# A change to a kernel

A Trainium2 kernel in raw Bass. Each change is traced through the code before it is run; then its result is given, and at the end why.

## The inputs

From the reference program:

~~~python
kernel_name = 'mk_recurrent_d4_jaxref_r8_f5cb34'
~~~

The reference program's inputs, by name, type and shape:

~~~text
L0_attn_X: float32 [2, 1024, 128]
L0_attn_Wq: float32 [2048, 128]
L0_attn_Wk: float32 [2048, 128]
L0_attn_Wv: float32 [2048, 128]
L0_attn_Wo: float32 [128, 2048]
L0_attn_lambda_q1: float32 [8, 128]
L0_attn_lambda_k1: float32 [8, 128]
L0_attn_lambda_q2: float32 [8, 128]
L0_attn_lambda_k2: float32 [8, 128]
L0_attn_rms_scale: float32 [256]
L0_ffn_w1_w: float32 [512, 128]
L0_ffn_w1_s: float32 [512]
L0_ffn_w2_w: float32 [512, 128]
L0_ffn_w2_s: float32 [512]
L0_ffn_h1_w: float32 [512, 512]
L0_ffn_h1_s: float32 [512]
L0_ffn_h2_w: float32 [512, 512]
L0_ffn_h2_s: float32 [512]
L0_ffn_w3_w: float32 [128, 512]
L0_ffn_w3_s: float32 [128]
L1_attn_W_qkv: float32 [384, 128]
L1_attn_W_o: float32 [128, 128]
L1_ffn_gate_w: float32 [8, 128]
L1_ffn_expert_w1: float32 [8, 128, 256]
L1_ffn_expert_w2: float32 [8, 256, 128]
L1_ffn_ln_gamma: float32 [128]
L1_ffn_ln_beta: float32 [128]
L2_attn_attn_circuit_params: float32 [16, 8]
L2_attn_ffn_circuit_params: float32 [16]
L2_attn_w1: float32 [512, 16]
L2_attn_b1: float32 [512]
L2_attn_w2: float32 [128, 512]
L2_attn_b2: float32 [128]
L2_attn_gamma1: float32 [128]
L2_attn_beta1: float32 [128]
L2_attn_gamma2: float32 [128]
L2_attn_beta2: float32 [128]
L2_ffn_gate_w: float32 [16, 128]
L2_ffn_Wg: float32 [16, 512, 128]
L2_ffn_Wu: float32 [16, 512, 128]
L2_ffn_Wd: float32 [16, 128, 512]
L2_ffn_Sg: float32 [256, 128]
L2_ffn_Su: float32 [256, 128]
L2_ffn_Sd: float32 [128, 256]
L3_attn_W1: float32 [128, 384]
L3_attn_b1: float32 [384]
L3_attn_W2: float32 [128, 128]
L3_attn_b2: float32 [128]
L3_ffn_kernel: float32 [128, 128]
L3_ffn_bias: float32 [128]
L3_ffn_a: float32 [128, 16]
L3_ffn_b: float32 [16, 128]
~~~

## The kernel

This version passes the check below. Parts that the changes do not touch are left out, as marked.

~~~python
import math
from contextlib import ExitStack
import numpy as np
import concourse.bass as bass
from concourse import mybir
F32 = mybir.dt.float32
F32R = mybir.dt.float32r
BF16 = mybir.dt.bfloat16
U32 = mybir.dt.uint32
I32 = mybir.dt.int32
ALU = mybir.AluOpType
ACT = mybir.ActivationFunctionType
AX = mybir.AxisListType
ADD, SUB, MUL, MAX, MIN = ALU.add, ALU.subtract, ALU.mult, ALU.max, ALU.min
T = 2048
NT = 16
# ... lines 17 to 23 left out
class Prog:
# ... lines 25 to 39 left out
    def dma(self, e, fn, *after):
        t = Tok("dma")
        mine = self.dmas[e]
        prev = [mine[-self.NDMA]] if len(mine) >= self.NDMA else []
        mine.append(t)
        self.q[e].append((fn, self._flat(after) + self.floor[e] + prev, t, True))
        self.floor[e] = []
        for d in self.q[e][-1][1]:
            d.used = True
        return t
# ... lines 50 to 100 left out
        self.free = []
# ... lines 102 to 105 left out
    def next(self):
        s = self.slots[self.n % len(self.slots)]
        self.n += 1
        return s
def f(ap):
    return ap.bitcast(F32)
# ... lines 112 to 139 left out
def build(nc, A, out, dbg=None):
    P = Prog()
    ctx = ExitStack()
    with ctx:
        uses = {}
        def sb(name, shape, dt=F32, where=None):
            uses[name] = uses.get(name, 0) + 1
            if uses[name] > 1:
                name = f"{name}_{uses[name]}"
            return (where or ctx).enter_context(nc.sbuf_tensor(name, shape, dt))
# ... lines 150 to 152 left out
        off, _ = make_consts()
# ... lines 154 to 156 left out
        X = sb("X", [128, NT, 128])
        t_x = P.dma("sp", lambda e: e.dma_start(X[:, :, :], A["L0_attn_X"].rearrange("b (n p) d -> p (b n) d", p=128)))
        def cst(k, rows=slice(0, 128)):
            return C[rows, off[k][0]:off[k][1]]
# ... lines 161 to 166 left out
        XN = sb("XN", [128, NT, 128])
        XNT = sb("XNT", [128, T])
        G = sb("G", [128, NT, 128])
        st = sb("st", [128, NT, 6])
        sm = sb("sm", [128, 8, NT])
        def dve(fn, *after):
            return P.op("dve", fn, *after)
# ... lines 174 to 179 left out
        def copy(e, o, i, *after):
            if e == "act":
                return P.op("act", lambda g: g.activation(o, i, ACT.Copy), *after)
            return P.op(e, lambda g: g.tensor_copy(o, i), *after)
        def tt(e, o, a, b, op, *after):
            return P.op(e, lambda g: g.tensor_tensor(o, a, b, op), *after)
        def ts(e, o, a, s1, s2, op0, op1, *after):
            if s2 is None:
                return P.op(e, lambda g: g.tensor_scalar(o, a, s1, None, op0), *after)
            return P.op(e, lambda g: g.tensor_scalar(o, a, s1, s2, op0, op1), *after)
# ... lines 190 to 192 left out
        def fn(o, i, func, scale, bias, *after):
            return P.op("act", lambda g: g.activation(o, i, func, scale=scale, bias=bias), *after)
        def mm(o, l, r, start, stop, *after, skip=False):
            return P.op("pe", lambda g: g.matmul(o, l, r, start=start, stop=stop, skip_group_check=skip), *after)
        def tr(o, i, *after):
            n = i.shape[0]
            return P.op("pe", lambda g: g.transpose(o, i, ident[0:n, 0:n]), *after)
# ... lines 200 to 234 left out
        def layer0():
            with ExitStack() as L:
                H, S2 = 8, 1.0 / math.sqrt(128)
# ... lines 238 to 247 left out
                tn = norm(X, XN, t_x)
# ... lines 249 to 268 left out
        def attn0(K, H, S2, LI, xh, xl, xt, nlam, t_lam, ST):
# ... lines 270 to 276 left out
            E = [XNT[:, :].rearrange("p (j c) -> p j c", j=2), G[:, :, :].rearrange("p (j n) d -> p j (n d)", j=2)]
# ... lines 278 to 282 left out
            sc = sb("sc", [128, 12, 8], F32, K)
            nm, ss = sb("nm", [128, 2, 8], F32, K), sb("ss", [128, 2, 2, 8], F32, K)
            o_init = [xt]
            S = [Slot(bank(0, 2)), Slot(bank(2, 2))]
# ... lines 287 to 370 left out
            def scores(g, half, beside):
# ... lines 372 to 384 left out
                x = act(lambda e: e.activation(es.ap, s.ap, ACT.Exp, bias=nm[:, half, i:i + 1], scale=1.0,
                                               accum_out=ss[:, par, half, i:i + 1]), m, es.free)
# ... lines 387 to 404 left out
            def turn(g, g4):
                d, t0 = ds[g]
# ... lines 407 to 498 left out
            for g in range(NG + 8):
                u, i = divmod(g, 8)
                live, mid, tail = g < NG, 0 <= g - 1 < NG, 0 <= g - 2 < NG
                beside = [lambda p=p: aside(g, p) for p in (0, 2)]
# ... lines 503 to 545 left out
        def ffn0(K, xh, xl, ST):
# ... lines 547 to 553 left out
            def col(name, n):
                v = sb("c" + name, [128, n], F32, K)
                return v, P.dma("sp", lambda e: e.dma_start(v[:, :], A[name].rearrange("(c p) -> p c", p=128),
# ... lines 557 to 559 left out
            (g1h, g1l), t3 = wload("g1", [128, 4, 512], A["h1T"].rearrange("(c p) n -> p c n", p=128))
            (g2h, g2l), t4 = wload("g2", [128, 4, 512], A["h2T"].rearrange("(c p) n -> p c n", p=128))
            (w3h, w3l), t5 = wload("w3", [128, 4, 128], A["w3T"].rearrange("(c p) n -> p c n", p=128))
            s1, d1 = col("L0_ffn_w1_s", 4)
            s2, d2 = col("L0_ffn_w2_s", 4)
# ... lines 565 to 570 left out
            R = Ring([bank(i) for i in range(8)])
# ... lines 572 to 574 left out
            for c in range(4):
# ... lines 576 to 578 left out
                def put(j, m, src_t, tm):
                    h_, l_ = hb[b][j]
                    a = copy("pool", h_[:, m, :], tm.ap, src_t, hfree[b][j])
                    bb = tt("dve", l_[:, m, :], tm.ap, f(h_[:, m, :]), SUB, a)
                    tm.free = [bb]
                    tk[j].extend([a, bb])
                for m in range(4):
                    ms = slice(128 * m, 128 * m + 128)
                    pa, pb_ = R.next(), R.next()
# ... lines 588 to 590 left out
                    s_ = fn(tm.ap, pa.ap, ACT.Silu, s1[:, m:m + 1], 0.0, a, d1, tm.free)
                    pa.free = [s_]
                    v = stt(tm.ap, pb_.ap, s2[:, m:m + 1], tm.ap, MUL, MUL, bb, s_, d2)
                    pb_.free = [v]
                    put(0, m, v, tm)
                for j, (gh, gl), sv, dd, tw in ((0, (g1h, g1l), s3, d3, t3), (1, (g2h, g2l), s4, d4, t4)):
                    hh, hl = hb[b][j]
                    for m in range(4):
                        ms = slice(128 * m, 128 * m + 128)
                        pa = R.next()
# ... lines 601 to 604 left out
                        s_ = fn(tm.ap, pa.ap, ACT.Gelu, sv[:, m:m + 1], 0.0, a, dd, tm.free)
# ... lines 606 to 609 left out
                pa = R.next()
# ... lines 611 to 614 left out
                g_ = gt.next()
                s_ = fn(g_.ap, pa.ap, ACT.Silu, s5[:, 0:1], 0.0, a, d5, g_.free)
                pa.free = [s_]
                p_ = tt("dve", ST[:, cs], ST[:, cs], g_.ap, MUL, s_)
                g_.free = [p_]
                pb_ = R.next()
                for j in range(4):
                    t = tr(pb_.ap[:, 128 * j:128 * j + 128], ST[:, 512 * c + 128 * j:512 * c + 128 * j + 128], p_, pb_.free if j == 0 else None)
                r = tt("dve", X[:, 4 * c:4 * c + 4, :], X[:, 4 * c:4 * c + 4, :], pb_.ap.rearrange("p (j d) -> p j d", j=4), ADD, t)
                pb_.free = [r]
        def bc(ap, shape):
            return ap.unsqueeze(ap.ndim).to_broadcast(shape)
        def load(tile, src, *after, slow=False):
            return P.dma("sp", lambda e: e.dma_start(tile, src, allow_slow_non_contiguous=slow), *after)
# ... lines 629 to 631 left out
        def prep(K, xh, xl):
            tn = norm(X, XN, t_x)
            xt, xf = [], []
            def sink(c, ps, t):
                cs = slice(512 * c, 512 * c + 512)
                w = copy("act", XNT[:, cs], ps, t)
                if xh is None:
                    xf.append(w)
                    return [w]
                a = copy("act", xh[:, cs], ps, t)
                b = tt("dve", xl[:, cs], XNT[:, cs], f(xh[:, cs]), SUB, a, w)
                xt.extend([a, b])
                xf.append(w)
                return [w, a]
            to_T(XN, tn, (0, 1, 2, 3), sink)
            return xt, xf, tn
        def layer_norm(src, dst, gam, bet, *after):
            a = norm(src, dst, *after)
            g = bc(gam[0], [128, 128, NT]).rearrange("p d n -> p n d")
            b = bc(bet[0], [128, 128, NT]).rearrange("p d n -> p n d")
            c = tt("dve", dst, dst, g, MUL, a, gam[1])
            return tt("dve", dst, dst, b, ADD, c, bet[1])
        def wsplit2(K, name, shape, src, eng="pool"):
# ... lines 655 to 658 left out
            b = tt(eng, lo[:], raw[:], f(hi[:]), SUB, a)
            return hi, lo, [a, b]
        def ffn1(xh, xl, xt, xf):
            with ExitStack() as K:
                gw = sb("gw", [128, 8], F32, K)
                t_g = load(gw[:, :], A["gate1T"])
# ... lines 665 to 667 left out
                lg, pr, oh, cd = [sb(n, [128, NT, 8], F32, K) for n in ("lg", "pr", "oh", "cd")]
# ... lines 669 to 679 left out
                ps = bank(4)[:, 0:128].rearrange("p (n e) -> p n e", e=8)
                for i in range(NT):
                    t = mm(ps[:, i, :], XNT[:, 128 * i:128 * i + 128], gw[:, :], True, True, xf, t_g)
                a = dve(lambda g: g.tensor_reduce(v[:, 0, :], ps, AX.X, MAX), t)
                a = tt("dve", lg[:], ps, bc(v[:, 0, :], [128, NT, 8]), SUB, a)
                a = fn(lg[:], lg[:], ACT.Exp, 1.0, 0.0, a)
                a = dve(lambda g: g.tensor_reduce(v[:, 1, :], lg[:], AX.X, ADD), a)
                a = dve(lambda g: g.reciprocal(v[:, 1, :], v[:, 1, :]), a)
                a = tt("dve", pr[:], lg[:], bc(v[:, 1, :], [128, NT, 8]), MUL, a)
                a = dve(lambda g: g.tensor_reduce(v[:, 2, :], pr[:], AX.X, MAX), a)
                b = ts("dve", v[:, 3, :], v[:, 2, :], 1e-8, None, ADD, None, a)
                b = dve(lambda g: g.reciprocal(v[:, 3, :], v[:, 3, :]), b)
                t_val = tt("dve", v[:, 4, :], v[:, 2, :], v[:, 3, :], MUL, b)
                a = tt("dve", cd[:], pr[:], bc(v[:, 2, :], [128, NT, 8]), ALU.is_equal, a)
                pf = bc(cst("pref"), [128, 8, NT]).rearrange("p e n -> p n e")
                a = tt("dve", cd[:], cd[:], pf, MUL, a)
                a = dve(lambda g: g.tensor_reduce(v[:, 5, :], cd[:], AX.X, MAX), a)
                a = tt("dve", oh[:], cd[:], bc(v[:, 5, :], [128, NT, 8]), ALU.is_equal, a)
                tb = Ring([bank(5), bank(6)])
                t_oh = []
                for c in range(4):
                    s = tb.next()
                    for j in range(4):
                        t = tr(s.ap[0:8, 128 * j:128 * j + 128], oh[:, 4 * c + j, :], a, s.free if j == 0 else None)
# ... lines 704 to 711 left out
                def wload(e):
# ... lines 713 to 716 left out
                    for raw, h_, l_ in ((w1r, w1h, w1l), (w2r, w2h, w2l)):
                        a = copy("pool", h_[:, i], raw[:, i], d)
                        r += [a, tt("pool", l_[:, i], raw[:, i], f(h_[:, i]), SUB, a)]
# ... lines 720 to 722 left out
                def choose(e, c):
# ... lines 724 to 726 left out
                    t = mm(s.ap, selb[:, 128 * e:128 * e + 128], ohT[:, cs], True, True, t_s, t_oh, s.free)
# ... lines 728 to 733 left out
                for e in range(8):
                    i = e % 2
                    for c in range(4):
# ... lines 737 to 741 left out
                        for m in range(2):
# ... lines 743 to 746 left out
                            g_ = fn(tm.ap, s.ap, ACT.Gelu, 1.0, 0.0, t, tm.free)
                            s.free = [g_]
                            hb = hh.next()
                            h_, l_ = hb.ap[0][:, :], hb.ap[1][:, :]
                            a = copy("act", h_, tm.ap, g_, hb.free)
                            b = tt("dve", l_, tm.ap, f(h_), SUB, a)
                            tm.free = [b]
                            pend.append((e, c, m, hb, [a, b]))
                            if len(pend) > 3:
                                down1(pend.pop(0), w2h, w2l, wts, wfree)
                    mfree[i] = t
                while pend:
                    last = down1(pend.pop(0), w2h, w2l, wts, wfree)
# ... lines 760 to 762 left out
                for c in range(4):
                    s = tb.next()
                    for j in range(4):
                        n = 4 * c + j
                        t = tr(s.ap[:, 128 * j:128 * j + 128], YS[:, 128 * n:128 * n + 128], t_y, mfree, BC.slots[0].free, BC.slots[1].free)
                    r_all.append(tt("dve", YT[:, 4 * c:4 * c + 4, :], s.ap.rearrange("p (j d) -> p j d", j=4),
                                    bc(v[:, 4, 4 * c:4 * c + 4], [128, 4, 128]), MUL, t, t_val))
                a = layer_norm(YT[:, :, :], YT[:, :, :], gam, bet, r_all)
                fn(G[:, :, :], YT[:, :, :], ACT.Silu, 1.0, 0.0, a)
# ... lines 772 to 781 left out
        def attn_weights(K, E, kind):
# ... lines 783 to 789 left out
            early = sb("early", [128, 1408], F32, E)
            R, WV, zr, b1r = early[:, 0:384], early[:, 384:512], early[:, 512:1024], early[:, 1024:1408]
            t_w = load(R, A["WqkvT"] if kind == 1 else A["L3_attn_W1"])
            t_wo = load(WO[:, :], A["W1oT"] if kind == 1 else A["L3_attn_W2"])
            if kind == 1:
                part = lambda w: R[:, 128 * w:128 * w + 128].rearrange("p (h d) -> p h d", h=16)
            else:
                part = lambda w: R[:, :].rearrange("p (h t d) -> p t h d", h=16, t=3)[:, w]
            t_z = pool(lambda g: g.memset(zr[:, :], 0.0))
            t_w4 = []
            t_wv = copy("pool", WV[:, :].rearrange("p (h d) -> p h d", h=16), part(2), t_w)
            for w in range(2):
                z8 = zr[:, 0:128].rearrange("p (h d) -> p h d", d=8)
                for g4 in range(3):
                    a = copy("pool", W4h[:, w, :, g4, :], part(w), t_w)
                    t_w4 += [a, tt("pool", W4l[:, w, :, g4, :], part(w), f(W4h[:, w, :, g4, :]), SUB, a)]
                t_w4 += [copy("pool", W4h[:, w, :, 3, :], z8, t_z), copy("pool", W4l[:, w, :, 3, :], z8, t_z)]
            m3 = cst("m3")
# ... lines 808 to 810 left out
            if kind == 3:
# ... lines 812 to 814 left out
                a = [load(bq[32 * hh + 8 * g3:32 * hh + 8 * g3 + 8, w, :], b1v[w, hh], a, slow=True)
                     for w in range(2) for g3 in range(3) for hh in range(4)]
            t_b = [ts("pool", bm[:, w, :], bq[:, w, :], m3[:, w:w + 1], None, MUL, None, a) for w in range(2)]
            t_id = copy("pool", identb[:, :], ident)
            if kind == 1:
                t_mk = copy("pool", mk[:, :], cst("band"))
            else:
                t_mk = [copy("pool", mk[:, 0:128], cst("caus")), copy("pool", mk[:, 128:256], cst("causT"))]
            va = VA[:, 0:NT * 144].rearrange("p (n h c) -> p n h c", n=NT, c=9)
            t_1 = [pool(lambda g: g.memset(va[:, :, :, 8:9], 1.0)), pool(lambda g: g.memset(VA[:, NT * 144:], 0.0))]
            def values(xf):
                t_v = []
                for c in range(4):
                    B = bank(4 + c)
                    for j in range(4):
                        n = 4 * c + j
                        t = mm(B[:, 128 * j:128 * j + 128], XNT[:, 128 * n:128 * n + 128], WV[:, :], True, True, xf, t_wv)
                    o = va[:, 4 * c:4 * c + 4, :, 0:8]
                    i4 = B.rearrange("p (n h d) -> p n h d", n=4, h=16)
# ... lines 834 to 841 left out
        def attn_small(kind, xh, xl, xt, xf, weights):
            W4h, W4l, t_w4, WO, t_wo, b2r, t_b2, bq, bm, t_b, identb, t_id, mk, t_mk, VA, t_1 = weights
            with ExitStack() as K:
                m3 = cst("m3")
# ... lines 846 to 849 left out
                QH = [[Slot(sb(f"QH{i}", [128, 1024], F32R, K)) for i in range(4)] for _ in range(3)]
                t_z = dve(lambda g: g.memset(scratch[:, 0:512], 0.0))
                def clear(n, engines):
                    for s in QH[n]:
                        s.free = [copy(e, s.ap[:, 512 * c:512 * c + 512], scratch[:, 0:512], t_z) for c, e in enumerate(engines)]
# ... lines 855 to 868 left out
                MM = [XNT[:, 1024 * i:1024 * i + 1024].rearrange("p (i c) -> p i c", i=8) for i in range(2)]
                t_mm = [dve(lambda g: g.memset(XNT[:, :], 0.0))]
# ... lines 871 to 876 left out
                def project(n, w, ck, MI=MI):
# ... lines 878 to 883 left out
                    e1 = fn(h_.ap, MI.ap, ACT.Identity, m3[:, w:w + 1], bm[:, w, q:q + 1], t, t_b, h_.free)
                    MI.free = [e1]
                    if w:
                        ks = KS[n % 3]
                        e2 = stt(ks.ap[:, o], MI.ap, bq[:, w, q:q + 1], f(h_.ap), ADD, SUB, e1, ks.free)
                        MI.free.append(e2)
                        k_t.setdefault(n, []).append(e2)
                    else:
                        e3 = stt(h_.ap, MI.ap, bq[:, w, q:q + 1], f(h_.ap), ADD, SUB, e1)
# ... lines 893 to 899 left out
                def rows(x):
# ... lines 901 to 905 left out
                    def reduce(o, i, t):
                        return dve(lambda g: g.tensor_reduce(o, i, AX.X, MAX, negate=True), t, t_mm, mm_free[n % 2])
                    if kind == 3:
# ... lines 909 to 915 left out
                        for i, c0, c1, first in parts:
                            def step(i=i, c0=c0, c1=c1, first=first):
                                b_ = RS.next()
                                wd = max(c1 - c0, 256)
                                t = mm(b_.ap[:, 0:wd], s.ap[:, 128 * i:128 * i + 128], ks.ap[:, c0:c0 + wd], True, first, after, b_.free)
                                if not first:
                                    t = mm(b_.ap[:, c1 - c0 - 128:c1 - c0], identb[:, :], mk[:, 0:128], False, True, t_id, t_mk)
# ... lines 923 to 930 left out
                    else:
                        for i2 in range(4):
                            def step(i2=i2):
                                b_ = RS.next()
                                for i in (2 * i2, 2 * i2 + 1):
                                    r = rng(i)
                                    o = b_.ap[:, 256 * (i % 2):256 * (i % 2) + 256]
                                    mm(o, s.ap[:, 128 * i:128 * i + 128], ks.ap[:, r:r + 256], True, False, after, b_.free)
                                    u = r - 128 * i + 128
                                    t = mm(o, identb[:, :], mk[:, u:u + 256], False, True, t_id, t_mk)
# ... lines 941 to 945 left out
                def maxima(n, c):
                    for j in range(4):
                        t = tr(MI.ap[:, 128 * j:128 * j + 128], MM[n % 2][:, 4 * c + j, :], mt[n], MI.free if j == 0 else None)
# ... lines 949 to 958 left out
                def cols(x):
# ... lines 960 to 965 left out
                    if kind == 3:
# ... lines 967 to 974 left out
                        for j, q0, q1 in parts:
                            def step(j=j, q0=q0, q1=q1):
# ... lines 977 to 980 left out
                                t = mm(c.ap[:, 0:wd], ks.ap[:, 128 * j:128 * j + 128], s.ap[:, q1 - wd:q1], True, not diag, after, c.free)
                                if diag:
                                    t = mm(c.ap[:, b0:b0 + 128], identb[:, :], mk[:, 128:256], False, True)
                                c.free = [fn(et.ap[:, j, q0:q1], c.ap[:, b0:wd], ACT.Exp, scale, 0.0, t, et.free)]
# ... lines 985 to 988 left out
                    else:
                        for j2 in range(4):
                            def step(j2=j2):
                                c = CS.next()
                                for j in (2 * j2, 2 * j2 + 1):
                                    r = rng(j)
                                    o = c.ap[:, 256 * (j % 2):256 * (j % 2) + 256]
                                    mm(o, ks.ap[:, 128 * j:128 * j + 128], s.ap[:, r:r + 256], True, False, after, c.free)
                                    u = r - 128 * j + 128
                                    t = mm(o, identb[:, :], mk[:, u:u + 256], False, True)
                                c.free = [fn(et.ap[:, 2 * j2:2 * j2 + 2, :].rearrange("p a c -> p (a c)"), c.ap, ACT.Exp, scale, 0.0, t, et.free)]
# ... lines 1000 to 1054 left out
                def give_out():
                    x, s, a = out_q.pop(0)
                    n, hh = divmod(x, 4)
                    b, q = quads[n]
                    for j in range(4):
                        t = tr(MI.ap[:, 128 * j:128 * j + 128], s.ap[:, 128 * j:128 * j + 128], a, MI.free if j == 0 else None)
                    s.free = [t]
                    v4 = MI.ap.rearrange("p (h i c) -> p h i c", h=2, c=32)
                    r = dve(lambda g: g.reciprocal(rc[:, :, :], v4[:, :, :, 8:9].rearrange("p h i c -> p h (i c)")), t)
                    MI.free = []
                    for k_ in range(2):
                        h = 4 * q + hh - 1 + k_
                        MI.free.append(tt("dve", AO[:, 8 * b:8 * b + 8, 8 * h:8 * h + 8], v4[:, k_, :, 0:8], bc(rc[:, k_, :], [128, 8, 8]), MUL, r))
                    ao.extend(MI.free)
                for i, (w, ck) in enumerate(((1, 0), (0, 0), (1, 1), (0, 1))):
                    project(0, w, ck, SB[i])
                clear(1, ("dve", "act"))
                for x in range(NH + 8):
# ... lines 1073 to 1089 left out
                    for k_ in range(14):
# ... lines 1091 to 1096 left out
                        if k_ % 3 == 1 and misc:
                            misc.pop(0)()
                    if hh == 3 and x < NH:
                        rows_end[n] = mt[n][-1]
                while out_q:
# ... lines 1102 to 1110 left out
                for c in range(4):
                    s = rg.next()
                    for j in range(4):
                        t = tr(s.ap[:, 128 * j:128 * j + 128], AO[:, where[4 * c + j], :], ao, s.free if j == 0 else None)
# ... lines 1115 to 1118 left out
                    for j in range(4):
                        t = mm(s.ap[:, 128 * j:128 * j + 128], at.ap[:, 128 * j:128 * j + 128], WO[:, :], True, True, a, t_wo, s.free if j == 0 else None)
# ... lines 1121 to 1123 left out
                    g_ = G[:, 4 * c:4 * c + 4, :]
                    if kind == 3:
                        a = tt("dve", o, sv, bc(b2r, [128, 128, 4]).rearrange("p d j -> p j d"), ADD, t, t_b2, xd[-2:-1])
                        s.free = [a]
                        a = tt("dve", o, o, g_, MUL, a)
                    else:
                        a = tt("dve", o, sv, g_, MUL, t, xd[-2:-1])
                        s.free = [a]
                    xd.append(tt("dve", X[:, 4 * c:4 * c + 4, :], X[:, 4 * c:4 * c + 4, :], o, ADD, a))
            P.barrier()
        def layer1():
            with ExitStack() as K:
                xh, xl = sb("xh", [128, T], F32R, K), sb("xl", [128, T], F32R, K)
                with ExitStack() as E:
                    weights, values = attn_weights(K, E, 1)
                    xt, xf, _ = prep(K, xh, xl)
                    values(xf)
                    ffn1(xh, xl, xt, xf)
                attn_small(1, xh, xl, xt, xf, weights)
        def ffn3(xf):
            with ExitStack() as K:
# ... lines 1145 to 1151 left out
                B = bank(0)
                a = dve(lambda g: g.tensor_reduce(s8[:, 0:1], kw[:, :], AX.X, MAX, apply_absolute_value=True), t1)
                a = tr(B[0:1, 0:128], s8[:, 0:1], a)
                a = dve(lambda g: g.tensor_reduce(row[0:1, 0:1], B[0:1, 0:128], AX.X, MAX), a)
                a = mm(B[:, 128:129], cst("ones")[0:1, :], row[0:1, 0:1], True, True, a)
                a = ts("dve", s8[:, 1:2], B[:, 128:129], 1.0 / 7.0, None, MUL, None, a)
                b = dve(lambda g: g.reciprocal(s8[:, 2:3], s8[:, 1:2]), a)
                b = ts("dve", kw[:, :], kw[:, :], s8[:, 2:3], RND, MUL, ADD, b)
                b = ts("dve", kw[:, :], kw[:, :], -RND, 7.0, ADD, MIN, b)
                b = ts("dve", kw[:, :], kw[:, :], -8.0, s8[:, 1:2], MAX, MUL, b)
                a = mm(bank(5)[:, 0:128], la[:, :], lb[:, :], True, True, t2, t3)
                t_k = tt("dve", kw[:, :], kw[:, :], bank(5)[:, 0:128], ADD, a, b)
                R = Ring([bank(i) for i in range(1, 5)])
                for c in range(4):
                    s = R.next()
                    for j in range(4):
                        n = 4 * c + j
                        t = mm(s.ap[:, 128 * j:128 * j + 128], XNT[:, 128 * n:128 * n + 128], kw[:, :], True, True, t_k, xf, s.free if j == 0 else None)
                    g_ = G[:, 4 * c:4 * c + 4, :]
                    a = tt("dve", g_, s.ap.rearrange("p (j d) -> p j d", j=4), bc(bias, [128, 128, 4]).rearrange("p d j -> p j d"), ADD, t, tb)
                    s.free = [a]
                    fn(g_, g_, ACT.Silu, 1.0, 0.0, a)
            P.barrier()
        def layer3():
            with ExitStack() as K:
                xh, xl = sb("xh", [128, T], F32R, K), sb("xl", [128, T], F32R, K)
                with ExitStack() as E:
                    weights, values = attn_weights(K, E, 3)
                    xt, xf, _ = prep(K, xh, xl)
                    values(xf)
                    ffn3(xf)
                attn_small(3, xh, xl, xt, xf, weights)
        def cosine(v, k, n, half_pi, *after):
            c1 = float(np.float32(6.28125))
            c2 = float(np.float32(2 * math.pi - 6.28125))
            a = ts("dve", k, v, 1.0 / (2 * math.pi), 0.25, MUL, ADD, *after)
            a = ts("dve", k, k, RND, -RND, ADD, ADD, a)
            b = stt(v, k, -c1, v, MUL, ADD, a)
# ... lines 1190 to 1196 stand in the diff
                gb = [bcast_rows(L, "L2_attn_" + n, 128) for n in ("gamma1", "beta1", "gamma2", "beta2")]
                w1 = sb("l2w1", [16, 512], F32, L)
                w2 = sb("l2w2", [128, 4, 128], F32, L)
                b1, b2 = sb("l2b1", [128, 4], F32, L), sb("l2b2", [128, 1], F32, L)
                tw = [load(w1[:, :], A["l2w1T"]), load(w2[:, :, :], A["l2w2T"].rearrange("(c p) n -> p c n", p=128)),
                      load(b1[:, :], A["L2_attn_b1"].rearrange("(c p) -> p c", p=128), slow=True),
                      load(b2[:, :], A["L2_attn_b2"].rearrange("(c p) -> p c", p=128), slow=True)]
                X1 = sb("X1", [128, NT, 128], F32, L)
                k = sb("kk", [128, T], F32, L)
                c = S[:, :, :].rearrange("p n d -> p (n d)")
                a = copy("pool", S[:, :, :], XN[:, :, :], tn)
# ... lines 1208 to 1220 stand in the diff
                yT = Ring([sb(f"yT{i}", [128, 512], F32, L)[:, :] for i in range(2)])
                hf = None
                last = []
                hold = {"hf": None}
                steps = []
                for cc in range(4):
                    st_ = {}
                    def first(cc=cc, st_=st_):
                        s = R.next()
                        for j in range(4):
                            t = tr(s.ap[0:16, 128 * j:128 * j + 128], q[:, 4 * cc + j, :], a, s.free if j == 0 else None)
# ... lines 1232 to 1234 left out
                    def up(m, cc=cc, st_=st_):
                        s = R.next()
                        t = mm(s.ap, w1[:, 128 * m:128 * m + 128], qT[:, 512 * cc:512 * cc + 512], True, True, st_["z"], tw, s.free)
                        s.free = [fn(hT[0][:, m, :], s.ap, ACT.Relu, 1.0, b1[:, m:m + 1], t, hold["hf"])]
                        st_["h"] += s.free
                    def down(m, st_=st_):
                        if m == 0:
                            st_["s"] = R.next()
                        s = st_["s"]
                        t = mm(s.ap, w2[:, m, :], hT[0][:, m, :], m == 0, m == 3, st_["h"], s.free if m == 0 else None)
# ... lines 1245 to 1248 left out
                        st_["r"] = fn(y.ap, s.ap, ACT.Identity, 1.0, b2[:, 0:1], t, y.free)
                        s.free = [st_["r"]]
                        st_["y"] = y
                    def add(cc=cc, st_=st_):
                        s = R.next()
                        y = st_["y"]
                        for j in range(4):
                            t = tr(s.ap[:, 128 * j:128 * j + 128], y.ap[:, 128 * j:128 * j + 128], st_["r"], s.free if j == 0 else None)
# ... lines 1257 to 1262 left out
            return steps, lambda: layer_norm(X1[:, :, :], S[:, :, :], gb[2], gb[3], last)
        def ranks(psum, m_b, beforeb, onesb, *after):
            mm(psum.rearrange("p t e -> p (t e)"), beforeb, m_b.rearrange("p t e -> p (t e)"), True, True, *after)
            for t0 in range(NT - 1):
                n = NT - 1 - t0
                src = bc(m_b[:, t0, :], [128, 16, n]).rearrange("p e n -> p n e")
                t = mm(psum[:, t0 + 1:, :], onesb, src, False, True, skip=True)
            return t
        def ffn2(S, xf, tn):
            E = 16
            xd = nc.dram_tensor("xn_rows", [T, 128], F32, kind="Internal").ap()
            yd = nc.dram_tensor("y_rows", [T, 128], F32, kind="Internal").ap()
            t_xd = P.dma("sp", lambda e: e.dma_start(xd.rearrange("(n p) d -> p n d", p=128), XN[:, :, :]), tn)
            with ExitStack() as K:
                R = Ring([bank(i) for i in (3, 4, 5, 6, 7)])
                sg, su, sd = sb("sgw", [128, 256], F32, K), sb("suw", [128, 256], F32, K), sb("sdw", [128, 2, 128], F32, K)
                t_s = [load(sg[:, :], A["SgT"]), load(su[:, :], A["SuT"]), load(sd[:, :, :], A["SdT"].rearrange("(c p) d -> p c d", p=128))]
                hb = Ring([sb(f"shb{i}", [128, 2, 512], F32, K) for i in range(2)])
                z = sb("z", [128, NT, 128], F32, K)
                a = pool(lambda g: g.memset(z[:, :, :], 0.0))
                t_yd = P.dma("sp", lambda e: e.dma_start(yd.rearrange("(n p) d -> p n d", p=128), z[:, :, :]), a)
                gw = sb("gw2", [128, 16], F32, K)
                t_g = load(gw[:, :], A["gate2T"])
                SC = sb("SC", [128, NT, 16], F32, K)
# ... lines 1287 to 1301 stand in the diff
                    def up(m):
                        if m == 0:
                            st_["b"] = hb.next()
                        h_ = st_["b"]
                        ms = slice(128 * m, 128 * m + 128)
                        s1, s2 = R.next(), R.next()
                        t1 = mm(s1.ap, sg[:, ms], XNT[:, cs], True, True, t_s, s1.free)
                        t2 = mm(s2.ap, su[:, ms], XNT[:, cs], True, True, s2.free)
                        g_ = fn(h_.ap[:, m, :], s1.ap, ACT.Gelu, 1.0, 0.0, t1, h_.free)
                        u = tt("dve", h_.ap[:, m, :], s2.ap, h_.ap[:, m, :], MUL, g_, t2)
                        s1.free, s2.free = [g_], [u]
                        st_["h"].append(u)
                    def down():
                        s, h_ = R.next(), st_["b"]
                        for j in range(4):
                            for m in range(2):
                                t = mm(s.ap[:, 128 * j:128 * j + 128], h_.ap[:, m, 128 * j:128 * j + 128], sd[:, m, :], m == 0, m == 1,
                                       st_["h"], s.free if j + m == 0 else None)
# ... lines 1320 to 1349 stand in the diff
                thr = f(cur[:, :])
                g1 = dve(lambda g: g.tensor_scalar(gt, s2f, thr, 0.0, ALU.is_gt, ADD, accum_out=cnt[:, 0:1]), b)
                g2 = ts("dve", eq, s2f, thr, None, ALU.is_equal, None, b)
                t = mm(B1[:, 0:1], cst("same_e"), cnt[:, 0:1], True, True, g1)
                need = ts("dve", cnt[:, 1:2], B1[:, 0:1], -1.0, 256.0, MUL, ADD, t)
                bb_, ob_ = sb("beforeb", [128, 128], BF16, K), sb("onesb", [128, 128], BF16, K)
                t_bo = [copy("dve", bb_[:, :], cst("before")), copy("dve", ob_[:, :], cst("ones"))]
                mb = sb("mb", [128, NT, 16], BF16, K)
                RK = sb("RK", [128, NT, 16], F32, K)
                def back(src, *after):
                    for j in range(2):
                        t = tr(B[:, 128 * j:128 * j + 128], src[:, j, :], *after)
                    return t
                t = back(EQ, g2)
                m1 = copy("dve", mb[:, :, :].rearrange("p t e -> p (t e)"), B[:, 0:256], t)
                r3 = bank(2)[:, 0:256].rearrange("p (t e) -> p t e", e=16)
                t = ranks(r3, mb[:, :, :], bb_[:, :], ob_[:, :], m1, t_bo)
                a = copy("dve", RK[:, :, :], r3, t)
                rkf = RK[:, :, :].rearrange("p (j i) e -> p j (i e)", j=2)
                for j in range(2):
                    t = tr(B[:, 256 + 128 * j:384 + 128 * j], rkf[:, j, :], a)
                rk2 = RK2[:, :, :].rearrange("p j t -> p (j t)")
                a = ts("dve", rk2, B[:, 256:512], cnt[:, 1:2], None, ALU.is_lt, None, t, need)
                a = tt("dve", rk2, rk2, eq, MUL, a)
                a = tt("dve", gt, gt, rk2, ADD, a)
                t = back(GT, a)
                SEL = sb("SEL", [128, NT, 16], F32, K)
                sv = B[:, 0:256].rearrange("p (t e) -> p t e", e=16)
# ... lines 1378 to 1380 left out
                a = stt(RK[:], r3, -999.0, SEL[:], ADD, MUL, t)
                t_rk = ts("dve", RK[:], RK[:], 999.0, None, ADD, None, a)
                R5 = sb("R5", [128, NT, 16, 5], BF16, K)
                lo_ = sb("slo", [128, NT, 16], F32, K)
                r5 = [copy("dve", R5[:, :, :, 0], cst("tokp").unsqueeze(2).to_broadcast([128, 16, 16])),
                      copy("dve", R5[:, :, :, 1], bc(cst("tokt"), [128, 16, 16]))]
                a = copy("dve", R5[:, :, :, 2], SC[:], t_sc)
                a = tt("dve", lo_[:], SC[:], R5[:, :, :, 2], SUB, a)
                a = copy("dve", R5[:, :, :, 3], lo_[:], a)
                a = tt("dve", lo_[:], lo_[:], R5[:, :, :, 3], SUB, a)
                r5.append(copy("dve", R5[:, :, :, 4], lo_[:], a))
                iob = sb("iob", [128, 256], BF16, K)
                t_io = copy("dve", iob[:, :], cst("iota"))
                OH = Ring([sb(f"OH{i}", [128, NT, 256], BF16, K) for i in range(2)])
                SP_ = Ring([bank(2), bank(3)])
                for s, o_ in zip((SP_.slots[0], SP_.slots[1]), (None, R.slots[0])):
                    s.free = [t_rk, o_.free if o_ else None]
                IX, WT = sb("IX", [128, 32], U32, K), sb("WT", [128, 32], F32, K)
# ... lines 1399 to 1402 left out
                HT = Ring([sb(f"HT{i}", [128, 4, 256], F32, K) for i in range(2)])
                EO = Ring([sb(f"EO{i}", [128, 2, 128], F32, K) for i in range(2)])
                GU = Ring([bank(4), bank(5), bank(6)])
                TBk = Slot(bank(7))
                for s, o_ in zip(GU.slots + [TBk], R.slots[1:]):
                    s.free = list(o_.free)
                OUTB = Slot(bank(0))
                OUTB.free = [t_rk]
                wfree = [None] * 3
                wt = {}
                def wload(e):
# ... lines 1414 to 1424 stand in the diff
                            t = mm(s.ap[:, 5 * hf:5 * hf + 5], oh.ap[:, t0, 128 * hf:128 * hf + 128], R5[:, t0, e, :], t0 == 0, t0 == NT - 1,
                                   o_t[t0], r5, s.free if hf + t0 == 0 else None)
                    oh.free = [t]
                    w = s5.next()
                    a = copy("act", w.ap[:, :, :], s.ap[:, 0:10].rearrange("p (h c) -> p h c", h=2), t, w.free)
                    s.free = [a]
                    ix = tt("dve", IX[:, 2 * e:2 * e + 2], w.ap[:, :, 0], w.ap[:, :, 1], ADD, a)
                    b = tt("dve", WT[:, 2 * e:2 * e + 2], w.ap[:, :, 3], w.ap[:, :, 4], ADD, a)
                    b = tt("dve", WT[:, 2 * e:2 * e + 2], WT[:, 2 * e:2 * e + 2], w.ap[:, :, 2], ADD, b)
                    w.free = [b]
                    xg = XG.next()
                    gts = [P.dma("pool", lambda g, hf=hf: g.indirect_dma_start(
                        xg.ap[:, hf, :], None, xd[:, :], bass.IndirectOffsetOnAxis(ap=IX[:, 2 * e + hf:2 * e + hf + 1], axis=0)),
                        ix, t_xd, xg.free) for hf in range(2)]
                    return xg, gts, b
                chain = [t_yd]
                def expert(e, xg, gts, w_t):
                    i = e % 3
                    for hf in range(2):
                        t = tr(TBk.ap[:, 128 * hf:128 * hf + 128], xg.ap[:, hf, :], gts, TBk.free)
                    xg.free = [t]
                    xt_ = XT_.next()
                    a = copy("act", xt_.ap, TBk.ap[:, 0:256], t, xt_.free)
                    TBk.free = [a]
                    ht = HT.next()
                    h_t = []
                    for m in range(4):
                        s = GU.next()
                        ms = slice(128 * m, 128 * m + 128)
                        mm(s.ap[:, 0:256], wg[:, i, ms], xt_.ap, True, True, a, wt[e], s.free)
                        t = mm(s.ap[:, 256:512], wu[:, i, ms], xt_.ap, True, True)
                        g_ = fn(ht.ap[:, m, :], s.ap[:, 0:256], ACT.Gelu, 1.0, 0.0, t, ht.free)
# ... lines 1457 to 1462 stand in the diff
                            t = mm(OUTB.ap[:, 128 * hf:128 * hf + 128], ht.ap[:, m, 128 * hf:128 * hf + 128], wd[:, i, 128 * m:128 * m + 128],
                                   m == 0, m == 3, h_t[m], OUTB.free if hf + m == 0 else None)
                    ht.free = [t]
                    wfree[i] = t
                    eo = EO.next()
                    a = [act(lambda g, hf=hf: g.activation(eo.ap[:, hf, :], OUTB.ap[:, 128 * hf:128 * hf + 128], ACT.Copy,
                                                           scale=WT[:, 2 * e + hf:2 * e + hf + 1]), t, w_t, eo.free) for hf in range(2)]
                    OUTB.free = a
                    chain[0] = eo.free = [P.dma("pool", lambda g, hf=hf: g.indirect_dma_start(
                        yd[:, :], bass.IndirectOffsetOnAxis(ap=IX[:, 2 * e + hf:2 * e + hf + 1], axis=0), eo.ap[:, hf, :], None,
# ... lines 1473 to 1489 stand in the diff
            P.barrier()
        def layer2():
            with ExitStack() as K:
                S = sb("S2br", [128, NT, 128], F32, K)
                _, xf, tn = prep(K, None, None)
                ffn2(S, xf, tn)
        for n, L in enumerate((layer0, layer1, layer2, layer3)):
            if n not in LAYERS:
                continue
            L()
            if dbg is not None and n in dbg:
                td = P.dma("sp", lambda e, n=n: e.dma_start(dbg[n].rearrange("(n p) d -> p n d", p=128), X[:, :, :]))
                for q in P.floor.values():
                    q.append(td)
        end = P.dma("sp", lambda e: e.dma_start(out.rearrange("b (n p) d -> p (b n) d", p=128), X[:, :, :]))
        P.op("sp", lambda e: e.nop(), end, list(P.dmas.values()))
# ... lines 1506 to 1533 left out
~~~

## The check

Each version is built for the chip and then run in the instruction-level simulator with its race detector on. The run must end, and the outputs must be finite and agree with the reference within bounds. A version can fail by a data race, a semaphore race, a deadlock, NaN or inf, wrong values, a read of memory that it has not written, or a refusal by the build. The simulator fills memory that was never written with NaN and refuses most reads of bytes that still belong to an earlier tile.

## Change 1, to the kernel above

~~~diff
--- before.py
+++ after.py
@@ -1190,7 +1190,7 @@
             b = stt(v, k, -c2, v, MUL, ADD, b)
             b = ts("dve", v, v, float(np.float32(1.570795)), float(np.float32(-4.712388)), MIN, MAX, b)
             return fn(v, v, ACT.Sin, 1.0, half_pi, b)
-        def attn2(L, S, R, tn):
+        def attn2(L, S, R, tn, early):
             if True:
                 hp = sb("hp", [128, 1], F32, L)
                 t_hp = dve(lambda g: g.memset(hp[:, :], float(np.float32(math.pi / 2))))
@@ -1208,13 +1208,18 @@
                 a = cosine(c, k[:, :], T, hp[:, :], a, t_hp)
                 g8 = c.rearrange("p (g d) -> p g d", d=8)
                 for d in range(1, 8):
+                    early.pop(0)()
                     a = tt("dve", g8[:, :, d], g8[:, :, d], g8[:, :, d - 1], MUL, a)
                 a = tt("dve", S[:, :, :], S[:, :, :], XN[:, :, :], ADD, a)
+                for _ in range(3):
+                    early.pop(0)()
                 x1 = layer_norm(S[:, :, :], X1[:, :, :], gb[0], gb[1], a)
                 q = sb("q16", [128, NT, 16], F32, L)
                 a = copy("dve", q[:, :, :], X1[:, :, 0:16], x1)
                 a = cosine(q[:, :, :].rearrange("p n d -> p (n d)"), k[:, 0:256], 256, hp[:, :], a)
                 for d in range(1, 16):
+                    if early and d % 3 == 0:
+                        early.pop(0)()
                     a = tt("dve", q[:, :, d], q[:, :, d], q[:, :, d - 1], MUL, a)
                 qT = sb("qT", [16, T], F32, L)
                 hT = [sb(f"hT{i}", [128, 4, 512], F32, L) for i in range(1)]
@@ -1287,15 +1292,25 @@
                 v = sb("v2", [128, 2, NT], F32, K)
                 B = bank(0)
                 ps = B[:, 0:256].rearrange("p (n e) -> p n e", e=16)
-                for i in range(NT):
-                    t = mm(ps[:, i, :], XNT[:, 128 * i:128 * i + 128], gw[:, :], True, True, xf, t_g)
-                a = dve(lambda g: g.tensor_reduce(v[:, 0, :], ps, AX.X, MAX), t)
-                a = tt("dve", SC[:], ps, bc(v[:, 0, :], [128, NT, 16]), SUB, a)
-                a = fn(SC[:], SC[:], ACT.Exp, 1.0, 0.0, a)
-                a = dve(lambda g: g.tensor_reduce(v[:, 1, :], SC[:], AX.X, ADD), a)
-                a = dve(lambda g: g.reciprocal(v[:, 1, :], v[:, 1, :]), a)
-                t_sc = tt("dve", SC[:], SC[:], bc(v[:, 1, :], [128, NT, 16]), MUL, a)
-                beside, finish = attn2(K, S, R, tn)
+                S2, GT, EQ, RK2 = [sb(n, [128, 2, 128], F32, K) for n in ("S2", "GT", "EQ", "RK2")]
+                scf = SC[:, :, :].rearrange("p (j i) e -> p j (i e)", j=2)
+                s2f = S2[:, :, :].rearrange("p j t -> p (j t)")
+                g = {}
+                def g0():
+                    for i in range(NT):
+                        g["t"] = mm(ps[:, i, :], XNT[:, 128 * i:128 * i + 128], gw[:, :], True, True, xf, t_g)
+                def g1():
+                    a = dve(lambda e: e.tensor_reduce(v[:, 0, :], ps, AX.X, MAX), g["t"])
+                    a = tt("dve", SC[:], ps, bc(v[:, 0, :], [128, NT, 16]), SUB, a)
+                    g["t"] = fn(SC[:], SC[:], ACT.Exp, 1.0, 0.0, a)
+                def g2():
+                    a = dve(lambda e: e.tensor_reduce(v[:, 1, :], SC[:], AX.X, ADD), g["t"])
+                    a = dve(lambda e: e.reciprocal(v[:, 1, :], v[:, 1, :]), a)
+                    g["sc"] = tt("dve", SC[:], SC[:], bc(v[:, 1, :], [128, NT, 16]), MUL, a)
+                def g3():
+                    for j in range(2):
+                        t = tr(B[:, 256 + 128 * j:384 + 128 * j], scf[:, j, :], g["sc"])
+                    g["s2"] = copy("dve", s2f, B[:, 256:512], t)
                 def shared(c):
                     cs = slice(512 * c, 512 * c + 512)
                     st_ = {"h": []}
@@ -1320,30 +1335,36 @@
                         h_.free = [t]
                         s.free = [copy("act", G[:, 4 * c:4 * c + 4, :], s.ap.rearrange("p (j d) -> p j d", j=4), t)]
                     return [lambda: up(0), lambda: up(1), down]
+                early = [g0, g1, g2, g3]
                 for c in range(4):
-                    beside += shared(c)
-                per_bit = -(-len(beside) // 30)
-                S2, GT, EQ, RK2 = [sb(n, [128, 2, 128], F32, K) for n in ("S2", "GT", "EQ", "RK2")]
-                scf = SC[:, :, :].rearrange("p (j i) e -> p j (i e)", j=2)
-                for j in range(2):
-                    t = tr(B[:, 256 + 128 * j:384 + 128 * j], scf[:, j, :], t_sc)
-                s2f = S2[:, :, :].rearrange("p j t -> p (j t)")
-                a = copy("dve", s2f, B[:, 256:512], t)
-                cur, cand, dl = sb("cur", [128, 1], U32, K), sb("cand", [128, 1], U32, K), sb("dl", [128, 1], U32, K)
+                    early += shared(c)
+                beside, finish = attn2(K, S, R, tn, early)
+                while early:
+                    early.pop(0)()
+                t_sc, a = g["sc"], g["s2"]
+                per_bit = -(-len(beside) // 15)
+                cur, cand, dl = sb("cur", [128, 1], U32, K), sb("cand", [128, 3], U32, K), sb("dl", [128, 1], U32, K)
+                cn3, j3, dg = sb("cn3", [128, 3], F32, K), sb("j3", [128, 3], F32, K), sb("dg", [128, 1], F32, K)
+                hold_j = None
                 cnt = sb("cnt", [128, 2], F32, K)
                 junk = sb("junk", [128, 256], F32, K)
                 B1 = bank(1)
                 b = dve(lambda g: g.memset(cur[:, :], 0))
                 rd = None
-                for bit in range(29, -1, -1):
-                    b = ts("dve", cand[:, :], cur[:, :], 1 << bit, None, ALU.bitwise_or, None, b)
-                    c_ = dve(lambda g: g.tensor_scalar(junk[:, :], s2f, f(cand[:, :]), 0.0, ALU.is_ge, ADD, accum_out=cnt[:, 0:1]), b, a)
-                    t = mm(B1[:, 0:1], cst("same_e"), cnt[:, 0:1], True, True, c_)
-                    d = ts("dve", dl[:, :], B1[:, 0:1], 256.0, float(1 << bit), ALU.is_ge, MUL, t)
+                for bit in range(28, -1, -2):
+                    b = [ts("dve", cand[:, k:k + 1], cur[:, :], (k + 1) << bit, None, ALU.bitwise_or, None, b) for k in range(3)]
+                    c_ = [dve(lambda g, k=k: g.tensor_scalar(junk[:, :], s2f, f(cand[:, k:k + 1]), 0.0, ALU.is_ge, ADD, accum_out=cn3[:, k:k + 1]),
+                              b[k], a, hold_j) for k in range(3)]
+                    hold_j = c_[-1]
+                    t = mm(B1[:, 0:3], cst("same_e"), cn3[:, :], True, True, c_)
+                    d = dve(lambda g: g.tensor_scalar(j3[:, :], B1[:, 0:3], 256.0, 0.0, ALU.is_ge, ADD, accum_out=dg[:, :]), t)
+                    d = ts("dve", dl[:, :], dg[:, :], float(1 << bit), None, MUL, None, d)
                     b = tt("dve", cur[:, :], cur[:, :], dl[:, :], ALU.bitwise_or, d)
                     for _ in range(per_bit):
                         if beside:
                             beside.pop(0)()
+                while beside:
+                    beside.pop(0)()
                 finish()
                 gt = GT[:, :, :].rearrange("p j t -> p (j t)")
                 eq = EQ[:, :, :].rearrange("p j t -> p (j t)")
@@ -1414,11 +1435,17 @@
                     i = e % 3
                     wt[e] = [load(wg[:, i, :], A["WgT"][e], wfree[i]), load(wu[:, i, :], A["WuT"][e], wfree[i]),
                              load(wd[:, i, :].rearrange("p (c d) -> p c d", c=4), A["WdT"][e].rearrange("(c p) d -> p c d", p=128), wfree[i])]
+                marked = {}
+                def mark(e, part):
+                    if e >= E:
+                        return
+                    if part == 0:
+                        marked[e] = (OH.next(), [])
+                    oh, o_t = marked[e]
+                    for t0 in range(4 * part, 4 * part + 4):
+                        o_t.append(ts("dve", oh.ap[:, t0, :], iob[:, :], RK[:, t0, e:e + 1], None, ALU.is_equal, None, t_rk, t_io, oh.free))
                 def pick(e):
-                    oh = OH.next()
-                    o_t = []
-                    for t0 in range(NT):
-                        o_t.append(ts("dve", oh.ap[:, t0, :], iob[:, :], RK[:, t0, e:e + 1], None, ALU.is_equal, None, t_rk, t_io, oh.free))
+                    oh, o_t = marked.pop(e)
                     s = SP_.next()
                     for hf in range(2):
                         for t0 in range(NT):
@@ -1457,6 +1484,7 @@
                         u = tt("dve", ht.ap[:, m, :], s.ap[:, 256:512], ht.ap[:, m, :], MUL, g_)
                         s.free = [u]
                         h_t.append(u)
+                        mark(e + 3, m)
                     xt_.free = [t]
                     for hf in range(2):
                         for m in range(4):
@@ -1473,17 +1501,25 @@
                         compute_op=ADD), a, chain[0]) for hf in range(2)]
                 for e in range(3):
                     wload(e)
-                picked = [pick(0), pick(1)]
+                for e in range(2):
+                    for part in range(4):
+                        mark(e, part)
+                picked = [pick(0)]
+                for part in range(4):
+                    mark(2, part)
+                picked.append(pick(1))
                 for e in range(E):
                     if e + 2 < E:
                         picked.append(pick(e + 2))
                     expert(e, *picked.pop(0))
                     if e + 3 < E:
                         wload(e + 3)
-                t_in = P.dma("sp", lambda e: e.dma_start(z[:, :, :], yd.rearrange("(n p) d -> p n d", p=128)), chain[0])
+                yv = yd.rearrange("(n p) d -> p n d", p=128)
+                t_in = [P.dma(e_, lambda e, c=c: e.dma_start(z[:, 4 * c:4 * c + 4, :], yv[:, 4 * c:4 * c + 4, :]), chain[0])
+                        for c, e_ in enumerate(("sp", "act", "sp", "act"))]
                 for c in range(4):
                     g_ = G[:, 4 * c:4 * c + 4, :]
-                    a = tt("dve", g_, g_, z[:, 4 * c:4 * c + 4, :], ADD, t_in)
+                    a = tt("dve", g_, g_, z[:, 4 * c:4 * c + 4, :], ADD, t_in[c])
                     a = fn(g_, g_, ACT.Silu, 1.0, 0.0, a)
                     a = tt("dve", g_, g_, S[:, 4 * c:4 * c + 4, :], MUL, a)
                     tt("dve", X[:, 4 * c:4 * c + 4, :], X[:, 4 * c:4 * c + 4, :], g_, ADD, a)
~~~

### Trace

1. The hunks in order.
- `attn2` gains `early`; pops sit in the `g8` loop, after the `S + XN` add and in the `q` loop.
- The gate moves into closures `g0`..`g3` (bank 0, `v`, `SC`, `S2`), which store tokens in a new dict `g`. `S2, GT, EQ, RK2` are allocated earlier.
- `shared(c)` steps join `early` (ring `R`, banks 3-7, `hb`, `G`).
- The threshold search takes two bits a trip: `cand` [128,3], new `cn3`, `j3`, `dg`, `hold_j`, `B1[:, 0:3]`.
- `mark` is split from `pick` (ring `OH`, 2 slots); `expert` calls `mark(e + 3, m)`.
- `t_in` becomes four DMAs on sp, act, sp, act.

2. Can `early.pop(0)` run dry? `early` holds 4 + 4×3 = 16 entries. Unguarded pops number 7 + 3 = 10. The guarded ones at d = 3, 6, 9, 12, 15 take 5. One entry, `down` of c = 3, is left for `while early`. `g["sc"]` and `g["s2"]` are set at pops 3 and 4, before `t_sc, a = g["sc"], g["s2"]`.

3. Is the dict `g` shadowed? The closures use `lambda e:`. `lambda g: g.memset(...)` binds its own parameter. `g1 = dve(...)` and `g2 = ts(...)` rebind those names later, after the list captured the functions and they ran. `a` inside `g1`/`g2` is local, so `attn2`'s chain in `a` is untouched.

4. Bank 0. `g0` writes columns 0:256 and waits on `xf`, `t_g`. `g1` reads `ps` on DVE after `g["t"]`. `g3` writes 256:512 after `g["sc"]`, which descends from the SUB that last read `ps`, so PE and DVE do not meet in the bank. The copy to `s2f` waits on the last transpose; the Trainium skill, PSUM — Partial Sum Buffer, states that matmuls complete in program order. These dependencies equal the removed ones.

5. Does moving `shared` lose a wait? Its gate matmul `mm(s1.ap, ..., XNT[:, cs], True, True, t_s, s1.free)` names no `xf`. It relies on the earlier PE instruction that waited on `xf`: `g0` is pop 1, the first shared step is pop 5, so that wait still precedes it on PE. `R` slots are taken at step time with `s.free`; `up` sets both frees and `down` sets `s.free`, so the later `attn2` steps inherit them. No slot is held across steps in `shared`. `early` touches `G`, `hb`, `SC`, `S2`, `v`, none of `S`, `X1`, `k`, `q`. The final DVE read of `G` follows many ACT tokens later than the `G` copies through `chain[0]`.

6. Queue cycle? Every `after` token is created earlier in program order than its waiter, and each queue keeps that order; no wait points forward.

7. Search values. Bits run 28, 26, ..., 0: 15 trips covering bits 29..0 as before. Trip 1: candidates 1<<28, 2<<28, 3<<28 = 0x30000000, below 2^31. Counts fall as the candidate grows for positive floats, so `dg`, the number of columns with count ≥ 256, is the largest admissible k in 0..3. `dl = dg × 2^bit` is exact in fp32, at most 3×2^28, written to U32 as the old `float(1 << bit)` product was, from an F32 source. Last trip: `cur|1, |2, |3`, low bits still zero. The result equals the one-bit search. `mm(B1[:, 0:3], same_e, cn3)` is fp32, 3 columns in one bank; `j3` reads one PSUM input. `cn3` columns 0..2 and `dg` are written before their reads on each trip.

8. Ordering across trips. `cand` writes wait on `b`, the previous OR into `cur`, which descends from `d`, `t`, all `c_`. So the rewrite of `cand`, `cn3` (read by `mm`), `B1` (read by `j3`), `dg` and `dl` all follow their readers through tokens. After the loop `b` is again a single token for `g1`, `g2`. `cnt[:, 0:1]` is now first written by `g1`, before its matmul.

9. `junk` within a trip. The three `c_` all write `junk[:, :]` on DVE, each waiting on `b[k], a, hold_j`. `hold_j` is assigned only after the comprehension, so it is `None` on trip 1 and the previous trip's `c_[2]` later. The DVE order is b0, b1, b2, c0, c1, c2. c1 waits on b1 and c2 on b2, both issued before c0. No semaphore orders c0, c1, c2 against each other, yet they write the same 256 floats per partition. In the old code one writer a trip was chained through `b`. The Trainium skill, VectorE: DVE Perf Modes, says the drain between DVE ops is not a visibility fence and shows same-engine read-after-write needs a semaphore; it does not state a write-after-write guarantee. The queue is FIFO in issue, which is not completion. The code treats such writes as needing a token elsewhere (`xd[-2:-1]` on DVE rewrites of `o`, and `hold_j` itself). `P.op` and the emission code are left out. On the printed lines this is an unordered write-write pair on SBUF, on every trip from bit 28 on. The data is never read, so values are unaffected.

10. `OH` ring. Order: mark 0 (slot 0), mark 1 (slot 1), pick 0 (slot 0 free set), mark 2 (slot 0, waits on pick 0's last matmul), pick 1, then e = 0: pick 2, expert 0 marks 3 (slot 1, free from pick 1). Middle: e = 7: pick 9, mark 10 on slot 0, free from pick 8; pick 10 comes at e = 8. Last: e = 12 marks 15, e = 13 picks 15; `mark(16..18)` return. `oh.free` always holds the previous pick's token, and `o_t` has 16 entries at each pick. The local `m` and `t` in `expert` are unaffected.

11. `t_in`. Four DMAs read disjoint quarters of `yd` after `chain[0]` and write disjoint quarters of `z`; `z`'s earlier read `t_yd` heads the chain. Each add waits on `t_in[c]`. ACT may issue DMAs (HWDGE). Whether `P.dmas` has an "act" key and how DMA semaphores are assigned lies in left-out lines. The ACT DMAs wait on `chain[0]`, whose producers are earlier ACT instructions, so no cycle forms.

12. Space: new tiles add a few words per partition; `S2`..`RK2` only move within `K`.

13. Weighing. Steps 2-8, 10 and 11 close on quoted lines. The one open item is step 9: three DVE writes to `junk` with no token between them, present on every schedule and met in the first search trip. A pass would need same-engine writes to count as ordered. The forecast is a data race on `junk`.

Verdict before the run: it fails with a data race (chance of passing: 42 in 100).

### Result

The version failed with a data race.

~~~text
RaceCondition: Single-core race (core 0)
WRITE(junk) without proper synchronization with prior op WRITE(junk) which is DVE instruction #2029, but this WRITE is only synchronized with DVE instructions through #2027.
Prior Instruction I-24737 : DVE TensorScalarPtr wait:S[s_dve]>=1949 out=[dt.float32@junk_set:[[256, 128], [1, 256]], dt.float32@cn3_set:[[3, 128], [1, 1]]] in=[dt.float32@S2_set:[[256, 128], [1, 256]], dt.float32@cand_set:[[3, 128], [1, 1]], 0] op0=AluOpType.is_ge reverse0=False op1=AluOpType.add reverse1=False apply_transpose=False is_tensor_scalar_addr=False is_scalar_tensor_tensor=False is_tensor_tensor_scan=False negate_second_output=False  update:S[s_dve]++1
Current Instruction I-24739 : DVE TensorScalarPtr wait:S[s_dve]>=1950 out=[dt.float32@junk_set:[[256, 128], [1, 256]], dt.float32@cn3_set+1:[[3, 128], [1, 1]]] in=[dt.float32@S2_set:[[256, 128], [1, 256]], dt.float32@cand_set+1:[[3, 128], [1, 1]], 0] op0=AluOpType.is_ge reverse0=False op1=AluOpType.add reverse1=False apply_transpose=False is_tensor_scalar_addr=False is_scalar_tensor_tensor=False is_tensor_tensor_scan=False negate_second_output=False  update:S[s_dve]++1
~~~

## Trying a fix

Step 9 found this: DVE instruction #2029 (I-24737, `cn3` column 0) writes `junk`, and I-24739 (`cn3_set+1`) rewrites it synchronized only through #2027. `hold_j` must advance within each trip, making each of the three writers wait for its predecessor; no extra SBUF is needed.

~~~diff
--- before.py
+++ after.py
@@ -1354,7 +1354,9 @@
                 for bit in range(28, -1, -2):
                     b = [ts("dve", cand[:, k:k + 1], cur[:, :], (k + 1) << bit, None, ALU.bitwise_or, None, b) for k in range(3)]
-                    c_ = [dve(lambda g, k=k: g.tensor_scalar(junk[:, :], s2f, f(cand[:, k:k + 1]), 0.0, ALU.is_ge, ADD, accum_out=cn3[:, k:k + 1]),
-                              b[k], a, hold_j) for k in range(3)]
-                    hold_j = c_[-1]
+                    c_ = []
+                    for k in range(3):
+                        hold_j = dve(lambda g, k=k: g.tensor_scalar(junk[:, :], s2f, f(cand[:, k:k + 1]), 0.0, ALU.is_ge, ADD, accum_out=cn3[:, k:k + 1]),
+                                     b[k], a, hold_j)
+                        c_.append(hold_j)
                     t = mm(B1[:, 0:3], cst("same_e"), cn3[:, :], True, True, c_)
                     d = dve(lambda g: g.tensor_scalar(j3[:, :], B1[:, 0:3], 256.0, 0.0, ALU.is_ge, ADD, accum_out=dg[:, :]), t)
~~~

Each write of `junk` now waits on the token of the write before it, within a trip and across trips. All three tokens still reach the matmul through `c_`. Every new wait points backward on DVE, so no deadlock arises, and neither space nor values change. The remaining risk is a fault hidden behind the early stop, in the `mark` and `pick` ring or the DMAs issued from ACT; the printed waits there appear complete, so a pass is likely. Chance of passing: 88 in 100.

The patched version passed the check.

The pass confirms that chaining the three writers closes the race on `junk`. It cures the fault for the check, though not run on a chip. "`hold_j` must advance" is too strong: a separate slice of `junk` per candidate would also do, at more SBUF. `early`, `mark`, `pick` and the ACT DMAs passed only as part of the whole.

## Why change 1 failed

The deciding rule comes from the message: two writes of the same bytes on DVE need a wait or an explicit drain between them, and queue order does not count. Before the change each trip had one writer of `junk`, chained to the previous one through `b`, `d`, `t` and `c_`.

No printed line reads `junk`, and the counts go to separate columns of `cn3`, so on the printed lines the order of these writes changes no value.

On a chip. Only the checker objects to this; by the code and the pages no harm to the result on a chip follows (not run).

The trace in hindsight. The forecast was right, and step 9 decided it. One sentence of step 5 is false as written: `shared` does hold a slot across steps, since `st_["b"] = hb.next()` is taken in `up(0)` and kept through `up(1)` and `down`. The claim holds for the `R` slots only, and the slip does not bear on the verdict. In step 9, `xd[-2:-1]` names an add that reads `o`, so it guards a rewrite against an earlier read, and through that add's own wait against the earlier write too. Step 10 says that `oh.free` always holds the previous pick's token, but for `mark(0, ...)` and `mark(1, ...)` no pick has gone before. In step 11 the tokens in `chain[0]` are those of DMAs issued from "pool"; the ACT instructions are only what those DMAs waited on, and the waits still point backward. Step 13 counts step 11 as closed and step 9 as the one open item, although step 11 itself rests on left-out lines. The result settles the doubt of step 13: same-engine writes on DVE do not count as ordered by the queue alone. Step 9 rested partly on the left-out `P.op`, and step 11 left the "act" DMA queue open because its lines are left out; the patched version keeps those DMAs, the `early` pops and `mark` unchanged, so they build and pass in the simulator. The trace named no second fault, and the run of the patched version showed none.

To carry over. When one instruction per loop trip becomes several on the same engine (other than PE) in raw Bass, check their discarded outputs too: a scratch tile written by each needs a separate slice for each, or a wait that covers the previous writer, directly or through other tokens, or an explicit drain between the writers, and a token assigned after the comprehension orders only across trips.
